# A change to a kernel

A Trainium2 kernel in Tile for eight cores. Each change is traced through the code before it is run; then its result is given, and at the end why.

## The inputs

From the reference program:

~~~python
kernel_name = 'mk_adj_resnorm_d2_adj_r2_68d674'
_drawn_inputs = setup_float32
def setup_float32(seed: int=0):
    np.random.seed(seed)
    _w = jnp.asarray
    def _rec_inputs():
        import jax
        import jax.numpy as jnp
        _gk = jax.random.key(0)
        x = -0.000929 + 1 * jax.random.normal(jax.random.fold_in(_gk, 1), (8192, 64), jnp.float32)
        _a = jax.random.bernoulli(jax.random.fold_in(_gk, 2), 0.000488281, (8192, 8192))
        _a = jnp.logical_or(_a, jnp.swapaxes(_a, -1, -2))
        _a = jnp.logical_or(_a, jnp.eye(8192, dtype=bool))
        _af = _a.astype(jnp.float32)
        adj = _af
        return (x, adj)
    x, adj = _rec_inputs()
    def _L0_gnn_setup():
        import jax, jax.numpy as jnp
        import numpy as np
        N = 8192
        D_IN = 64
        D_OUT = 64
        EDGE_P = 0.002
        key = jax.random.key(0)
        kx, ka, kw = jax.random.split(key, 3)
        X = jax.random.normal(kx, (N, D_IN), dtype=jnp.float32)
        adj = (jax.random.uniform(ka, (N, N)) < EDGE_P).astype(jnp.float32)
        W = jax.random.normal(kw, (D_OUT, 2 * D_IN), dtype=jnp.float32) * (1.0 / np.sqrt(2 * D_IN))
        return {'X': X, 'adj': adj, 'W': W}
    _L0_gnn_all = _L0_gnn_setup()
    _L0_gnn_in = {k: v for k, v in _L0_gnn_all.items() if k in ('W',)}
    del _L0_gnn_all
    def _L1_gnn_setup():
        import jax, jax.numpy as jnp
        import numpy as np
        N = 8192
        IN_C = 64
        OUT_C = 64
        key = jax.random.key(0)
        k1, k2, k3 = jax.random.split(key, 3)
        x = jax.random.normal(k1, (N, IN_C), dtype=jnp.float32)
        adj = jax.random.uniform(k2, (N, N), dtype=jnp.float32)
        scale = jnp.sqrt(6.0 / (IN_C + OUT_C))
        weight = jax.random.uniform(k3, (IN_C, OUT_C), dtype=jnp.float32, minval=-scale, maxval=scale)
        return {'x': x, 'adj': adj, 'weight': weight}
    _L1_gnn_all = _L1_gnn_setup()
    _L1_gnn_in = {k: v for k, v in _L1_gnn_all.items() if k in ('weight',)}
    del _L1_gnn_all
    return {'x': x, 'adj': adj, 'L0_gnn_W': _L0_gnn_in['W'], 'L1_gnn_weight': _L1_gnn_in['weight']}
def setup_float32(seed=0):
    import zlib
    import numpy as np
    out = dict(_drawn_inputs(seed))
    spreads = {}
    factors = {}
    for name, (base, spread) in spreads.items():
        noise = np.random.default_rng([zlib.crc32(name.encode()), seed]).standard_normal(out[name].shape)
        drawn = base * np.exp(spread * noise) if base else spread * noise
        out[name] = jnp.asarray(drawn.astype(out[name].dtype))
    for name, factor in factors.items():
        out[name] = (out[name] * factor).astype(out[name].dtype)
    return out
def setup_inputs():
    return {k: jnp.asarray(v).astype(jnp.bfloat16) for k, v in setup_float32(0).items()}
~~~

## The kernel

This version passes the check below.

~~~python
from contextlib import ExitStack
from concourse import bass, mybir
from concourse.masks import make_identity
BF = mybir.dt.bfloat16
F32 = mybir.dt.float32
ALU = mybir.AluOpType
ACTF = mybir.ActivationFunctionType
ET = mybir.EngineType
N, D, R = 8192, 64, 8
NT = 8
NCH = 64
EPS = 1e-5
GROUPS = [list(range(8))]
def input_shard_spec():
    return {}
def kernel(tc, ins, outs):
    nc = tc.nc
    x, adj, W, Wg = ins["x"], ins["adj"], ins["L0_gnn_W"], ins["L1_gnn_weight"]
    out = outs[0]
    pid = nc.gpsimd.partition_id()
    with ExitStack() as st:
        big = st.enter_context(tc.sbuf_pool(name="big", bufs=1))
        shr = st.enter_context(tc.sbuf_pool(name="shr", bufs=1))
        work = st.enter_context(tc.sbuf_pool(name="work", bufs=2))
        stage = st.enter_context(tc.sbuf_pool(name="stage", bufs=5))
        pT = st.enter_context(tc.psum_pool(name="pT", bufs=2))
        pL = st.enter_context(tc.psum_pool(name="pL", bufs=2))
        pM = st.enter_context(tc.psum_pool(name="pM", bufs=2))
        pA = st.enter_context(tc.psum_pool(name="pA", bufs=1))
        xs = shr.tile([128, R, NT * D], BF, name="xs", tag="s0")
        sT = shr.tile([128, R, 4, 128], BF, name="sT", tag="s1")
        wsb = big.tile([D, 2 * D], BF, name="wsb")
        wg = big.tile([D, D], BF, name="wg")
        at = [big.tile([128, 32, 128, 2], BF, name=f"at{t}") for t in range(NT)]
        ident = big.tile([128, 128], BF, name="ident")
        identf = big.tile([128, 128], F32, name="identf")
        ye = big.tile([128, NCH, 66], BF, name="ye")
        wt = big.tile([128, 2, 2 * D], BF, name="wt")
        wcc = big.tile([D, D], BF, name="wcc")
        xm = big.tile([128, NT, D], BF, name="xm")
        sx = big.tile([128, 4, 128], BF, name="sx")
        xw1 = big.tile([128, NT, D], F32, name="xw1")
        x1 = big.tile([128, NT, D], F32, name="x1")
        zm = [big.tile([128, 1, D], BF, name=f"zm{t}") for t in range(NT)]
        ym = big.tile([128, NT, D], BF, name="ym")
        epst = big.tile([128, 1], F32, name="epst")
        with tc.manual_schedule(engines={ET.PE, ET.SP, ET.DVE, ET.Activation}):
            xv = x[:, :].rearrange("(g r kp t) f -> g kp r (t f)", g=4, r=R, t=NT)
            nc.scalar.dma_start(out=wsb[:], in_=W[:, :])
            nc.scalar.dma_start(out=wg[:], in_=Wg[:, :])
            for g in range(4):
                nc.sync.dma_start(out=xs[32 * g:32 * g + 32, :, :], in_=xv[g])
                if g == 1:
                    pid_sp = nc.sync.partition_id()
            nc.vector.memset(epst[:], EPS)
            warm = work.tile([128, 1], F32, name="warm")
            nc.scalar.activation(warm[:], epst[:], ACTF.Sqrt)
            pieces = {}
            def rows_of(t, ib):
                rows = adj[bass.ds(pid_sp * 256 + 2048 * ib, 256), :]
                return rows.rearrange("(kp t) (g c) -> t g kp c", t=NT, g=4)[t]
            def load(t, halves=1):
                for h in range(halves):
                    w = 2048 // halves
                    for ib in range(4):
                        s = stage.tile([128, w], BF, name="stg")
                        nc.sync.dma_start(out=s[:], in_=rows_of(t, ib)[:, :, h * w:(h + 1) * w])
                        pieces[t, h, ib] = (s, w)
            def flip(t, ib, h=0):
                s, w = pieces[t, h, ib]
                nr = w // 256
                iv = s[:].bitcast(F32).rearrange("p (r k b) -> p r b k", r=nr, b=4)
                of = at[t][:, h * nr * 4:(h + 1) * nr * 4, :, :].rearrange("p a i two -> p a (i two)").bitcast(F32)
                ov = of[:, :, ib * 32:(ib + 1) * 32].rearrange("p (r b) i -> p r b i", b=4)
                nc.vector.transpose(ov, iv)
            for t in range(NT):
                load(t, 2 if t == NT - 1 else 1)
            make_identity(nc, ident[:])
            nc.gpsimd.tensor_copy(identf[:], ident[:])
            nc.gpsimd.memset(ye[:, :, 64:66], 1.0)
            cen = work.tile([D, D], F32, name="cen")
            nc.vector.tensor_scalar(cen[:], ident[0:D, 0:D], 1.0 / D, None, op0=ALU.subtract)
            pw3 = pM.tile([128, 2 * D], BF, name="pm")
            for h in range(2):
                for w in range(2):
                    nc.tensor.transpose(pw3[h * D:(h + 1) * D, w * D:(w + 1) * D], wsb[:, w * D:(w + 1) * D], ident[0:D, 0:D])
            nc.vector.memset(wt[:], 0.0)
            for h in range(2):
                for w in range(2):
                    nc.vector.tensor_copy(wt[h * D:(h + 1) * D, w, h * D:(h + 1) * D], pw3[h * D:(h + 1) * D, w * D:(w + 1) * D])
            def xtr(r2):
                pt = pT.tile([128, 8, 128], BF, name="pt")
                for k in range(8):
                    nc.tensor.transpose(pt[:, k, :], xs[:, r2 * 2 + k // 4, (k % 4) * 128:(k % 4 + 1) * 128], ident[:])
                eng = nc.vector.tensor_copy if r2 == 1 else nc.scalar.copy
                eng(sT[:, r2 * 2:r2 * 2 + 2, :, :].rearrange("p r q k -> p (r q) k"), pt[:])
            def ymm(r2):
                for r in range(2 * r2, 2 * r2 + 2):
                    py = pM.tile([128, 8, D], F32, name="pm")
                    for k in range(4):
                        nc.tensor.matmul(py[:, 2 * k:2 * k + 2, :], lhsT=sT[:, r, k, :], rhs=wt[:, 1, :], start=True, stop=True)
                    nc.scalar.copy(ye[:, r * 8:r * 8 + 8, 0:D], py[:])
            wf = work.tile([D, D], F32, name="wf")
            nc.scalar.copy(wf[:], wg[:])
            pw = pM.tile([128, 128], F32, name="pm")
            nc.tensor.matmul(pw[0:D, 0:D], lhsT=wf[:], rhs=cen[:], start=True, stop=True)
            wtc = work.tile([D, D], F32, name="wtc")
            nc.scalar.copy(wtc[:], pw[0:D, 0:D])
            xtr(0)
            pw2 = pM.tile([128, 128], F32, name="pm")
            nc.tensor.matmul(pw2[0:D, 0:D], lhsT=wtc[:], rhs=cen[:], start=True, stop=True)
            nc.scalar.copy(wcc[:], pw2[0:D, 0:D])
            xtr(1)
            ymm(0)
            xtr(2)
            ymm(1)
            xtr(3)
            ymm(2)
            ymm(3)
            nc.gpsimd.tensor_copy(sx[:].rearrange("p q k -> p (q k)"),
                                  sT[:].rearrange("p r q k -> p r (q k)")[:, bass.ds(pid, 1), :].rearrange("p a k -> p (a k)"))
            nc.gpsimd.tensor_copy(xm[:].rearrange("p t f -> p (t f)"),
                                  xs[:, bass.ds(pid, 1), :].rearrange("p a k -> p (a k)"))
            def xw1_mm():
                py = pM.tile([128, 8, D], F32, name="pm")
                for k in range(4):
                    nc.tensor.matmul(py[:, 2 * k:2 * k + 2, :], lhsT=sx[:, k, :], rhs=wt[:, 0, :], start=True, stop=True)
                nc.scalar.copy(xw1[:], py[:])
            zall = shr.tile([128, R, NT, D], BF, name="zall", tag="s0")
            yall = shr.tile([128, R, NT, D], BF, name="yall", tag="s1")
            def lhs(t, r, tau):
                return at[t][:, r * 4 + tau // 2, :, tau % 2]
            pas, us = {}, {}
            def l1(t, rs):
                if t not in pas:
                    pas[t] = pL.tile([128, 66], F32, name="pa")
                for r in rs:
                    for tau in range(NT):
                        nc.tensor.matmul(pas[t][:, 0:65], lhsT=lhs(t, r, tau), rhs=ye[:, r * 8 + tau, 0:65],
                                         start=(r == 0 and tau == 0), stop=(r == R - 1 and tau == NT - 1))
            def postA(t, fast=False):
                pa = pas[t]
                deg = work.tile([128, 1], F32, name="deg")
                nc.vector.tensor_scalar(deg[:], pa[:, 64:65], 1.0, None, op0=ALU.max)
                nc.vector.reciprocal(deg[:], deg[:])
                h = work.tile([128, D], F32, name="h")
                nc.vector.scalar_tensor_tensor(h[:], pa[:, 0:D], deg[:], xw1[:, t, :], op0=ALU.mult, op1=ALU.add)
                ub = work.tile([128, D], BF, name="ub")
                nc.vector.scalar_tensor_tensor(ub[:], h[:], 0.0, xm[:, t, :], op0=ALU.max, op1=ALU.add)
                u = work.tile([128, D], F32, name="u")
                rstd = work.tile([128, 1], F32, name="rstd")
                eng = nc.vector if fast else nc.gpsimd
                nc.vector.scalar_tensor_tensor(u[:], h[:], 0.0, xm[:, t, :], op0=ALU.max, op1=ALU.add)
                mv = work.tile([128, 2], F32, name="mv")
                if fast:
                    st6 = work.tile([128, 6], F32, name="st6")
                    nc.vector.bn_stats(st6[:], u[:])
                    nc.vector.bn_aggr(mv[:], st6[:])
                us[t] = (ub, u, mv, rstd)
            def post_tr(t, fast=False):
                ub, u, mv, rstd = us[t]
                pt = pM.tile([128, 128], BF, name="pm")
                nc.tensor.transpose(pt[0:D, :], ub[:], ident[:])
                uT = work.tile([D, 128], BF, name="uT")
                if fast:
                    nc.scalar.activation(rstd[:], mv[:, 1:2], ACTF.Sqrt, bias=epst[:], scale=1.0)
                    nc.vector.tensor_copy(uT[:], pt[0:D, :])
                else:
                    nc.scalar.copy(uT[:], pt[0:D, :])
                    junk = work.tile([128, D], F32, name="junk")
                    nc.scalar.activation(junk[:], u[:], ACTF.Identity, scale=-1.0 / D, accum_out=mv[:, 0:1])
                    junk = work.tile([128, D], F32, name="junk")
                    nc.scalar.activation(junk[:], u[:], ACTF.Square, bias=mv[:, 0:1], accum_out=mv[:, 1:2])
                    nc.scalar.activation(rstd[:], mv[:, 1:2], ACTF.Sqrt, bias=epst[:], scale=1.0 / D)
                us[t] += (uT,)
            def post_mm(t):
                ub, u, mv, rstd, uT = us[t]
                pz = pM.tile([128, D], F32, name="pm")
                nc.tensor.matmul(pz[:], lhsT=uT[:], rhs=wcc[:], start=True, stop=True)
                us[t] += (pz,)
            def postB(t, fast=False):
                ub, u, mv, rstd, uT, pz = us[t]
                nc.vector.reciprocal(rstd[:], rstd[:])
                if fast:
                    nc.vector.tensor_scalar(zm[t][:, 0, :], pz[:], rstd[:], None, op0=ALU.mult)
                else:
                    nc.scalar.activation(zm[t][:, 0, :], pz[:], ACTF.Copy, scale=rstd[:])
            def post_x1(t, fast=False):
                ub, u, mv, rstd, uT, pz = us[t]
                nc.gpsimd.tensor_scalar(x1[:, t, :], u[:], mv[:, 0:1], rstd[:],
                                        op0=ALU.subtract if fast else ALU.add, op1=ALU.mult)
            acc = [pA.tile([128, 4, D], F32, name=f"acc{g}") for g in range(2)]
            started = [False, False]
            left = {(t, tau) for t in range(NT) for tau in range(NT)}
            def l2(units):
                for t, tau in units:
                    left.remove((t, tau))
                    g = t // 4
                    done = not any(q[0] // 4 == g for q in left)
                    for r in range(R):
                        nc.tensor.matmul(acc[g][:, t % 4, :], lhsT=lhs(t, r, tau), rhs=zall[:, r, tau, :],
                                         start=not started[g], stop=done and r == R - 1, skip_group_check=True)
                        started[g] = True
            def l2_x1(t):
                g = t // 4
                nc.tensor.matmul(acc[g][:, t % 4, :], lhsT=identf[:], rhs=x1[:, t, :], start=not started[g], stop=False,
                                 skip_group_check=True)
                started[g] = True
            def avail(tmax, taumax):
                return sorted((q for q in left if q[0] <= tmax and q[1] <= taumax), key=lambda q: (q[1], q[0]))
            with tc.collective(replica_groups=GROUPS, shared_outs=[zall[:], yall[:]], sems=NT + 2) as cc:
                def send(dst, src, k):
                    inc = cc.remote_dma_broadcast_einops(dst, src, remote_sem=cc.sems[k], repeat="R p t f -> S p R t f")
                    cc.wait_inc(cc.sems[k], inc, acquire=[dst])
                def send_z(t):
                    send(zall[:, :, t:t + 1, :], zm[t][:], t)
                L = NT - 1
                for t in range(NT):
                    p = t - 1
                    if t == 0:
                        for ib in range(4):
                            flip(0, ib)
                        l1(0, range(R))
                        xw1_mm()
                        continue
                    safe = avail(p, p - 2)
                    l2(safe[:4])
                    if t < L:
                        flip(t, 0)
                        flip(t, 1)
                        if t < 5:
                            flip(t, 2)
                    else:
                        for ib in range(4):
                            flip(t, ib, 0)
                    postA(p)
                    post_tr(p)
                    l2(safe[4:6])
                    post_mm(p)
                    if t < L:
                        flip(t, 3 if t < 5 else 2)
                        postB(p)
                        if t >= 5:
                            flip(t, 3)
                        send_z(p)
                        post_x1(p)
                        l2(avail(p, p - 1))
                        l1(t, range(R))
                        l2_x1(p)
                    else:
                        l1(t, range(4))
                        flip(t, 0, 1)
                        flip(t, 1, 1)
                        postB(p)
                        send_z(p)
                        post_x1(p)
                        flip(t, 2, 1)
                        flip(t, 3, 1)
                        l2(avail(p, p - 1))
                        l2_x1(p)
                        l1(t, range(4, 8))
                postA(L, True)
                fill = avail(L, L - 1)
                l2(fill[:4])
                post_tr(L, True)
                l2(fill[4:5])
                post_mm(L)
                postB(L, True)
                send_z(L)
                post_x1(L, True)
                l2(fill[5:])
                l2_x1(L)
                t = L
                for g in range(2):
                    l2(avail(4 * g + 3, t))
                    sq = work.tile([128, 4, D], F32, name="sq")
                    ss = work.tile([128, 4], F32, name="ss")
                    for q in range(4):
                        nc.scalar.activation(sq[:, q, :], acc[g][:, q, :], ACTF.Square, accum_out=ss[:, q:q + 1])
                    rs = work.tile([128, 4], F32, name="rs")
                    nc.scalar.activation(rs[:], ss[:], ACTF.Sqrt, bias=epst[:], scale=1.0 / D)
                    nc.vector.reciprocal(rs[:], rs[:])
                    nc.vector.tensor_tensor(ym[:, 4 * g:4 * g + 4, :], acc[g][:], rs[:].unsqueeze(2).to_broadcast([128, 4, D]), op=ALU.mult)
                    send(yall[:, :, 4 * g:4 * g + 4, :], ym[:, 4 * g:4 * g + 4, :], NT + g)
            ov = out[:, :].rearrange("(g r kp t) f -> g kp r (t f)", g=4, r=R, t=NT)
            for h in range(2):
                for g in range(4):
                    (nc.sync if g % 2 == 0 else nc.scalar).dma_start(
                        out=ov[g][:, :, h * 256:(h + 1) * 256],
                        in_=yall[32 * g:32 * g + 32, :, 4 * h:4 * h + 4, :].rearrange("p r t f -> p r (t f)"))
~~~

## The check

Each version is built for the chip and then run in the instruction-level simulator with its race detector on. The run must end, and the outputs must be finite and agree with the reference within bounds. A version can fail by a data race, a semaphore race, a deadlock, NaN or inf, wrong values, a read of memory that it has not written, or a refusal by the build. The simulator fills memory that was never written with NaN and refuses most reads of bytes that still belong to an earlier tile. Tile gives a tile its slot at its first write; tiles of one tag take their slots in the order in which the code first writes them, while other ready work may be reordered; a deadlock over slots is found when the kernel is built. The race detector takes semaphore waits and drains, with what follows from them, as order. Queue order serves between TensorE's matmuls and transposes, except in the row-tile case below; on another engine it does not order a compute instruction's write after an earlier compute instruction's read, whatever the distance. It also counts as data races, when nothing orders them, two engines on one PSUM bank and 32-partition quadrant, reads included; two matmuls from different row tiles of one tiling mode into one bank and quadrant; and two Pool instructions in which different Q7 cores both read or both write the same 16 partitions, the cores being counted from each operand's start partition. A wait on an engine's compute instruction covers its earlier compute instructions. Most reads of SBUF or PSUM bytes last written under another tensor's name are refused, padding included.

## Change 1, to the kernel above

~~~diff
--- before.py
+++ after.py
@@ -1,6 +1,8 @@
 from contextlib import ExitStack
 from concourse import bass, mybir
+from concourse.libnrt import PhysicalAddress
 from concourse.masks import make_identity
+from concourse.replica_groups import get_dma_mask_from_physical, logical_to_physical_core_id
 BF = mybir.dt.bfloat16
 F32 = mybir.dt.float32
 ALU = mybir.AluOpType
@@ -127,7 +129,8 @@
                     nc.tensor.matmul(py[:, 2 * k:2 * k + 2, :], lhsT=sx[:, k, :], rhs=wt[:, 0, :], start=True, stop=True)
                 nc.scalar.copy(xw1[:], py[:])
             zall = shr.tile([128, R, NT, D], BF, name="zall", tag="s0")
-            yall = shr.tile([128, R, NT, D], BF, name="yall", tag="s1")
+            yall = shr.tile([128, 2, R, 4 * D], BF, name="yall", tag="s1")
+            nc.gpsimd.memset(yall[:], 0.0)
             def lhs(t, r, tau):
                 return at[t][:, r * 4 + tau // 2, :, tau % 2]
             pas, us = {}, {}
@@ -281,10 +284,24 @@
                     nc.scalar.activation(rs[:], ss[:], ACTF.Sqrt, bias=epst[:], scale=1.0 / D)
                     nc.vector.reciprocal(rs[:], rs[:])
                     nc.vector.tensor_tensor(ym[:, 4 * g:4 * g + 4, :], acc[g][:], rs[:].unsqueeze(2).to_broadcast([128, 4, D]), op=ALU.mult)
-                    send(yall[:, :, 4 * g:4 * g + 4, :], ym[:, 4 * g:4 * g + 4, :], NT + g)
+                for arm in tc.SwitchCoreId([ET.Pool], n=256):
+                    rank = arm.logical % 8
+                    root = logical_to_physical_core_id(arm.logical - rank, arm.node_id_4, trn_type="TRN2")
+                    pa = PhysicalAddress.from_phys(root)
+                    mask = get_dma_mask_from_physical(int(arm) % 128, root)
+                    for g in range(2):
+                        cc.remote_dma(yall[:, g, rank, :], ym[:, 4 * g:4 * g + 4, :].rearrange("p t f -> p (t f)"),
+                                      remote_sem=cc.sems[NT + g], pid=pa.pnc, routing_id=pa.rid, dma_engine_mask=mask)
+                    if rank == 0:
+                        inc = 0
+                        for q in range(8):
+                            ps = logical_to_physical_core_id(arm.logical + q, arm.node_id_4, trn_type="TRN2")
+                            inc += bin(get_dma_mask_from_physical(ps, root)).count("1")
+                        for g in range(2):
+                            cc.wait_inc(cc.sems[NT + g], inc, acquire=[yall[:, g]])
             ov = out[:, :].rearrange("(g r kp t) f -> g kp r (t f)", g=4, r=R, t=NT)
             for h in range(2):
                 for g in range(4):
                     (nc.sync if g % 2 == 0 else nc.scalar).dma_start(
                         out=ov[g][:, :, h * 256:(h + 1) * 256],
-                        in_=yall[32 * g:32 * g + 32, :, 4 * h:4 * h + 4, :].rearrange("p r t f -> p r (t f)"))
+                        in_=yall[32 * g:32 * g + 32, h, :, :])
~~~

### Trace

1. The hunks, in the diff's order.
 - Imports: `PhysicalAddress`, `get_dma_mask_from_physical`, `logical_to_physical_core_id`.
 - `yall` changes from `[128, R, NT, D]` to `[128, 2, R, 4 * D]`, with the same tag `s1`. A Pool `memset` of zero is added.
 - Two `send(yall...)` broadcasts on `cc.sems[8]` and `cc.sems[9]` go, with the `wait_inc` inside each.
 - A `SwitchCoreId` on Pool is added. Every arm issues two `remote_dma` to a root, and only the arm with `rank == 0` waits.
 - The output DMA source becomes `yall[32 * g:32 * g + 32, h, :, :]`.

2. Size of `yall`. Old: 8·8·64 = 4096 bf16 elements per partition. New: 2·8·256 = 4096. `sT` is 8·4·128 = 4096. The `s1` slot stays at 8192 bytes, so there is no space change.

3. The slot of `yall`. Tag `s1` in `shr` has one buffer, first written as `sT` by `xtr(0)`. The new first write of `yall` is the `memset`. Does it overwrite `sT` while it is still needed? The readers of `sT` are the `ymm` matmuls and the Pool copy into `sx`. All stand above the `memset` in the code, and Tile orders the slot's new write behind the release of the old tile. `xw1_mm` comes later but reads `sx`, not `sT`.
 Can this close a cycle? The `memset` waits for PE work from `ymm(3)` and for Pool's own `sx` copy. Those depend on the `xs` and `wt` loads and on ACT and DVE copies, none of which depends on `yall`. No cycle.

4. Pool cores around the `memset`. Before it stand the copies to `sx` and `xm`, both over 128 partitions from partition 0. The `memset` also starts at 0 and spans 128, so each Q7 core touches only its own 16 partitions. The Trainium skill's GPSIMD page says consecutive Pool instructions do not synchronise the cores, but here no core touches another's partitions. Pool may write SBUF, and bf16 is a legal dtype.

5. The root's `memset` against remote writes. Could a peer's `ym` land in the root's `yall` before the zeroing finishes? `yall` is in `shared_outs=[zall[:], yall[:]]`, and the collective opens after the `memset` in the code. There is also a chain through the data: a peer's `ym` needs `acc[g]`, which needs `zall[:, r, tau, :]` for all r, root's r = 0 included. The root sends that from Pool in `send_z`. The root's sends come after the collective's entry, which names `yall`. How the helper signals readiness is not printed. The passing code uses the same entry to free an occupied `s1` slot for remote writers, so the entry must already wait for earlier accesses of that slot, and the `memset` is one more of them.

6. Index of the gather, with numbers. For g = 0, sender rank 3: the source `ym[:, 0:4, :]` becomes `[128, 256]`, and the destination `yall[:, 0, 3, :]` is `[128, 256]`. For g = 1: `ym[:, 4:8, :]` to `yall[:, 1, 3, :]`. Sixteen destinations (2 g × 8 ranks) of 256 elements cover 4096 elements exactly, without overlap.
 Is `rank` the same index as `pid`? Rows are taken at `pid_sp * 256`, and `xs[:, bass.ds(pid, 1), :]` uses the same number. `arm.logical % 8` equals it for a group starting on a multiple of 8, which `GROUPS` describes.

7. The output view. `ov[g]` is `[32, 8, 512]`, cut to `[32, 8, 256]`. The source `yall[32g:32g+32, h, :, :]` is `[32, 8, 256]`. Column h·256 + (t − 4h)·64 + f matches the order in which `ym` was flattened. All three dimensions agree, and the partitions are dim 0. The removed `rearrange` is no longer needed because the row is already flat.

8. Semaphore counts on the root. Each g has its own semaphore, `sems[8]` and `sems[9]`. Each of eight senders, root included, posts one DMA per g, with a mask computed from its own physical id and the root's. The waiter sums `bin(mask).count("1")` over q = 0..7 with the same function. Can a partial count pass the wait? The sum is the full total of one DMA per sender, so any missing engine leaves it short. The Trainium skill's DMA page says each participating engine posts a +1 after its data. If a masked remote DMA does the same, the sum is exact.
 Does the sender's id agree with the waiter's? The sender uses `int(arm) % 128`; the waiter uses `logical_to_physical_core_id(arm.logical + q, ...)`. These agree if `int(arm)` is the physical core. The lines deciding this are not printed; the names are consistent.

9. Non-root cores and the removed waits. With the broadcast gone, nobody increments a non-root core's `sems[8]` or `sems[9]`, and no non-root arm waits on them. No hang arises there. The out DMA on a non-root core reads `yall` written by the `memset` under its own name, so there is no NaN and no stale-tile read.

10. Order on the root between arrival and the store. `cc.wait_inc(..., acquire=[yall[:, g]])` for g = 0 and 1 covers all of `yall`. The SP and ACT stores read `yall` after the switch, and Tile treats a control-flow block as a unit, so the stores follow it. The `ym` reads by the remote DMAs follow the DVE writes of both halves, since the switch stands after the g loop.

11. What each core's `out` holds. Rank 0 stores the full result. Ranks 1 to 7 store zeros, since nothing but the `memset` writes their `yall`. Would that be wrong values? It would if every core's `out` is compared, and harmless if the result is taken from rank 0. The lines that choose this are not printed: the kernel gives only `input_shard_spec`. Zeroing solely to make the other ranks' stores defined fits a result taken from the root. This remains the main open risk.

12. Other users of the changed code. `send` is still used by `send_z` on `sems[0]` to `sems[7]`, unchanged. `sems=NT + 2` still supplies indices 8 and 9. `pT`, `pL`, `pM` and `pA` are untouched, so no PSUM bank changes.

13. Weighing. No race, cycle, illegal operand or undefined read follows from the printed lines. The riskiest new access is the set of peer writes to the root's `yall`, closed by `cc.wait_inc(cc.sems[NT + g], inc, acquire=[yall[:, g]])`. The strongest rival forecast is wrong values on ranks 1 to 7, which depends on whose output is compared; a total counted too high from the masks would be a hang. The forecast is a narrow pass.

Verdict before the run: it passes the check (chance of passing: 52 in 100).

### Result

The version passed the check.

## Why change 1 passed

A near version read memory that it had not written, or went out of bounds:

~~~text
concourse.bass_interp.WorkerFailure: Worker process crashed during simulation: 2 (exit code 1), 3 (exit code 1), 4 (exit code 1), 5 (exit code 1), 6 (exit code 1), 7 (exit code 1), 8 (exit code 1)
Worker 2 raised RuntimeError: Attempt to read data for sbuf tensor yall_354 (id: 78) accessed memory that's potentially conflicting with
- sT_121 (line 33, id: 7)
(The other workers' errors are in this exception's `raised`, and on stderr.)
~~~

From that version to this one:

~~~diff
--- before.py
+++ after.py
@@ -131,4 +131,5 @@
             zall = shr.tile([128, R, NT, D], BF, name="zall", tag="s0")
             yall = shr.tile([128, 2, R, 4 * D], BF, name="yall", tag="s1")
+            nc.gpsimd.memset(yall[:], 0.0)
             def lhs(t, r, tau):
                 return at[t][:, r * 4 + tau // 2, :, tau % 2]
~~~

Ranks 1 to 7 are where it could most easily have broken. After the change every `remote_dma` targets the root, so no peer writes those ranks' `yall`. Every core still runs the closing stores from `yall[32 * g:32 * g + 32, h, :, :]`. `yall` shares tag `s1` with `sT`, so without a local write those stores read `sT`'s bytes.

The near version did exactly that: workers 2 to 8, all but the first, crashed, and the one error printed, worker 2's, is a read of `yall_354` against `sT_121`. The one differing line, `nc.gpsimd.memset(yall[:], 0.0)`, writes the whole tile under its own name. The deciding rule is the check's: most reads of bytes last written under another tensor's name are refused, these stores' included. Only the other seven workers fail, which fits the root's tile being filled by eight senders.

On the root, `cc.wait_inc(cc.sems[NT + g], inc, acquire=[yall[:, g]])` executes nothing itself; it makes the later stores wait for the count. Only the root's arm announces a total. A reader after the join waits for the largest total over the arms, and the join pads the other arms up to it, so the common stores do not hang on the other cores. The zeros those cores store did not fail the comparison. A chip run: not run.

The trace in hindsight. The forecast was right, and step 9 decided it by finding the `memset` under `yall`'s own name on non-root cores.

Step 9 is false in "nobody increments a non-root core's `sems[8]` or `sems[9]`": the join pads those arms up to the root's count. Step 1 is false in "only the arm with `rank == 0` waits": `wait_inc` only declares there, and the stores after the join wait, on every core.

Step 3 is loose in "`wt` loads": `wt` is built on chip from `wsb` by PE transposes and DVE copies, which does not depend on `yall` either. Step 10's order comes from the acquired count, not from the block being a unit. Step 5 rested on unprinted readiness code, step 8 on unprinted mask functions. The pass settles, for the simulator, step 8's counts and step 11's doubt: zeros on ranks 1 to 7 do not fail the check.

To carry over. When a broadcast becomes a gather to one core, check that the other cores still write, under its own name, every buffer that their common code reads, especially one that reuses another tile's slot.
